# Post-LN block (RoPE cosine attention plus FP4 gated FFN) as one hand-synchronised, software-pipelined Bass kernel

A Trainium2 kernel in raw Bass, reviewed for correctness before it was run.

## The reference

~~~python
import numpy as np
import jax
import jax.numpy as jnp
def _softmax(x, axis=-1):
    return jax.nn.softmax(x, axis=axis)
def _gelu(x):
    return jax.nn.gelu(x, approximate=True)
def _silu(x):
    return jax.nn.silu(x)
def _sigmoid(x):
    return jax.nn.sigmoid(x)
def _layernorm(x, axis=-1, eps=1e-05):
    m = jnp.mean(x, axis=axis, keepdims=True)
    v = jnp.var(x, axis=axis, keepdims=True)
    return (x - m) / jnp.sqrt(v + eps)
def _scatter_add(tgt, idx, src, axis=0):
    return tgt.at[idx].add(src)
def _segment_sum(src, seg, n):
    return jax.ops.segment_sum(src, seg, n)
kernel_name = 'mk_seq_postln_d1_jaxref_r4_0025b4'
def setup_inputs(seed: int=0):
    np.random.seed(seed)
    _w = jnp.asarray
    def _L0_attn_setup():
        import jax, jax.numpy as jnp
        import numpy as np
        B, S, D = (2, 512, 256)
        H = 16
        HD = D // H
        SCALE = HD ** (-0.5)
        EPS = 1e-12
        def _rope_sin_cos(length, half, dtype):
            positions = jnp.arange(length, dtype=dtype)
            freqs = jnp.arange(half, dtype=dtype)
            inv_freq = 1.0 / 2500 ** (freqs / max(1, half))
            theta = jnp.einsum('s,f->sf', positions, inv_freq)
            return (jnp.sin(theta)[None, None], jnp.cos(theta)[None, None])
        def _rotate(x, sin, cos):
            x_even = x[..., 0::2]
            x_odd = x[..., 1::2]
            r_even = x_even * cos - x_odd * sin
            r_odd = x_even * sin + x_odd * cos
            return jnp.stack([r_even, r_odd], axis=-1).reshape(x.shape)
        key = jax.random.key(seed)
        k1, k2, k3 = jax.random.split(key, 3)
        tokens = jax.random.normal(k1, (B, S, D), dtype=jnp.float32)
        qkv_w = jax.random.normal(k2, (3 * D, D), dtype=jnp.float32) * D ** (-0.5)
        qkv_b = jnp.zeros((3 * D,), dtype=jnp.float32)
        out_w = jax.random.normal(k3, (D, D), dtype=jnp.float32) * D ** (-0.5)
        out_b = jnp.zeros((D,), dtype=jnp.float32)
        return {'tokens': tokens, 'qkv_w': qkv_w, 'qkv_b': qkv_b, 'out_w': out_w, 'out_b': out_b}
    _L0_attn_in = _L0_attn_setup()
    def _L0_ffn_setup():
        import jax, jax.numpy as jnp
        import numpy as np
        BLOCK = 16
        _GRID = jnp.array([0.0, 0.5, 1.0, 1.5, 2.0, 3.0, 4.0, 6.0], dtype=jnp.float32)
        _MID = jnp.array([0.25, 0.75, 1.25, 1.75, 2.5, 3.5, 5.0], dtype=jnp.float32)
        def fp4_quant_dequant(x):
            shape = x.shape
            xb = x.reshape(shape[:-1] + (shape[-1] // BLOCK, BLOCK))
            scale = jnp.max(jnp.abs(xb), axis=-1, keepdims=True) / 6.0
            scale = jnp.maximum(scale, jnp.float32(1e-12))
            xn = xb / scale
            idx = jnp.searchsorted(_MID, jnp.abs(xn))
            q = _GRID[idx] * jnp.sign(xn) * scale
            return q.reshape(shape)
        def fp4_linear(x, w):
            xq = fp4_quant_dequant(x)
            wq = fp4_quant_dequant(w)
            return jnp.einsum('bsk,nk->bsn', xq, wq)
        key = jax.random.key(seed)
        k1, k2, k3, k4 = jax.random.split(key, 4)
        H, I = (256, 704)
        x = jax.random.normal(k1, (4, 1024, H), dtype=jnp.float32)
        w_gate = jax.random.normal(k2, (I, H), dtype=jnp.float32) * 0.02
        w_up = jax.random.normal(k3, (I, H), dtype=jnp.float32) * 0.02
        w_down = jax.random.normal(k4, (H, I), dtype=jnp.float32) * 0.02
        return {'x': x, 'w_gate': w_gate, 'w_up': w_up, 'w_down': w_down}
    _L0_ffn_in = _L0_ffn_setup()
    _d = {'L0_attn_tokens': _L0_attn_in['tokens'], 'L0_attn_qkv_w': _L0_attn_in['qkv_w'], 'L0_attn_qkv_b': _L0_attn_in['qkv_b'], 'L0_attn_out_w': _L0_attn_in['out_w'], 'L0_attn_out_b': _L0_attn_in['out_b'], 'L0_ffn_w_gate': _L0_ffn_in['w_gate'], 'L0_ffn_w_up': _L0_ffn_in['w_up'], 'L0_ffn_w_down': _L0_ffn_in['w_down']}
    _x0 = _d['L0_attn_tokens']
    _d['L0_attn_tokens'] = jax.random.normal(jax.random.fold_in(jax.random.key(seed), 1), (8, 1024, 256), dtype=_x0.dtype)
    del _x0
    return _d
def reference(L0_attn_tokens, L0_attn_qkv_w, L0_attn_qkv_b, L0_attn_out_w, L0_attn_out_b, L0_ffn_w_gate, L0_ffn_w_up, L0_ffn_w_down):
    def _L0_attn_ref(tokens, qkv_w, qkv_b, out_w, out_b):
        import jax, jax.numpy as jnp
        import numpy as np
        B, S, D = (2, 512, 256)
        H = 16
        HD = D // H
        SCALE = HD ** (-0.5)
        EPS = 1e-12
        def _rope_sin_cos(length, half, dtype):
            positions = jnp.arange(length, dtype=dtype)
            freqs = jnp.arange(half, dtype=dtype)
            inv_freq = 1.0 / 2500 ** (freqs / max(1, half))
            theta = jnp.einsum('s,f->sf', positions, inv_freq)
            return (jnp.sin(theta)[None, None], jnp.cos(theta)[None, None])
        def _rotate(x, sin, cos):
            x_even = x[..., 0::2]
            x_odd = x[..., 1::2]
            r_even = x_even * cos - x_odd * sin
            r_odd = x_even * sin + x_odd * cos
            return jnp.stack([r_even, r_odd], axis=-1).reshape(x.shape)
        batch, length, _ = tokens.shape
        qkv = tokens @ qkv_w.T + qkv_b
        qkv = qkv.reshape(batch, length, 3, H, HD)
        qkv = jnp.transpose(qkv, (0, 3, 1, 2, 4))
        q, k, v = (qkv[..., 0, :], qkv[..., 1, :], qkv[..., 2, :])
        sin, cos = _rope_sin_cos(length, HD // 2, q.dtype)
        q = _rotate(q, sin, cos)
        k = _rotate(k, sin, cos)
        q = q / jnp.maximum(jnp.linalg.norm(q, axis=-1, keepdims=True), EPS)
        k = k / jnp.maximum(jnp.linalg.norm(k, axis=-1, keepdims=True), EPS)
        scores = jnp.einsum('bhqd,bhkd->bhqk', q, k) * SCALE
        attn = jax.nn.softmax(scores, axis=-1)
        out = jnp.einsum('bhqk,bhkd->bhqd', attn, v)
        out = jnp.transpose(out, (0, 2, 1, 3)).reshape(batch, length, D)
        return out @ out_w.T + out_b
    def _L0_ffn_ref(x, w_gate, w_up, w_down):
        import jax, jax.numpy as jnp
        import numpy as np
        BLOCK = 16
        _GRID = jnp.array([0.0, 0.5, 1.0, 1.5, 2.0, 3.0, 4.0, 6.0], dtype=jnp.float32)
        _MID = jnp.array([0.25, 0.75, 1.25, 1.75, 2.5, 3.5, 5.0], dtype=jnp.float32)
        def fp4_quant_dequant(x):
            shape = x.shape
            xb = x.reshape(shape[:-1] + (shape[-1] // BLOCK, BLOCK))
            scale = jnp.max(jnp.abs(xb), axis=-1, keepdims=True) / 6.0
            scale = jnp.maximum(scale, jnp.float32(1e-12))
            xn = xb / scale
            idx = jnp.searchsorted(_MID, jnp.abs(xn))
            q = _GRID[idx] * jnp.sign(xn) * scale
            return q.reshape(shape)
        def fp4_linear(x, w):
            xq = fp4_quant_dequant(x)
            wq = fp4_quant_dequant(w)
            return jnp.einsum('bsk,nk->bsn', xq, wq)
        gate = fp4_linear(x, w_gate)
        y = fp4_linear(x, w_up)
        h = jax.nn.silu(gate) * y
        return fp4_linear(h, w_down)
    x = L0_attn_tokens
    x = _layernorm(x + _L0_attn_ref(x, L0_attn_qkv_w, L0_attn_qkv_b, L0_attn_out_w, L0_attn_out_b), axis=-1)
    x = _layernorm(x + _L0_ffn_ref(x, L0_ffn_w_gate, L0_ffn_w_up, L0_ffn_w_down), axis=-1)
    return x
_drawn_inputs = setup_inputs
def setup_inputs(seed=0):
    import zlib
    import numpy as np
    out = dict(_drawn_inputs(seed))
    spreads = {'L0_attn_qkv_b': (0.0, 0.1), 'L0_attn_out_b': (0.0, 0.1)}
    factors = {}
    for name, (base, spread) in spreads.items():
        noise = np.random.default_rng([zlib.crc32(name.encode()), seed]).standard_normal(out[name].shape)
        drawn = base * np.exp(spread * noise) if base else spread * noise
        out[name] = jnp.asarray(drawn.astype(out[name].dtype))
    for name, factor in factors.items():
        out[name] = (out[name] * factor).astype(out[name].dtype)
    return out
~~~

## The kernel

A first version; none has passed the check yet.

The kernel runs QKV projection, rotary and normalised attention, output projection, layernorm, the FP4-quantised gated FFN and a second layernorm for 64 token tiles in a single pipeline. Seven stages run at fixed lags (`LAG`). Boundary units are unrolled and the steady stretches become `Fori` loops, with one counting semaphore per engine and stage. Queries and keys are split into fp16 high and low parts for near-fp32 scores. Softmax sums come from a ones block beside V, and the transposed attention output goes through a DRAM scratch before the output projection.

~~~python
from contextlib import ExitStack
import concourse.bass as bass
from concourse import mybir
ALU = mybir.AluOpType
ACT = mybir.ActivationFunctionType
AX_X = mybir.AxisListType.X
F32 = mybir.dt.float32
F16 = mybir.dt.float16
I32 = mybir.dt.int32
P = 128
FP4_BLOCK = 16
EXPONENT = 0x7F800000
SNAP = 1.5 * 2.0 ** 22
BELOW = 1.0 - 2.0 ** -24
QK_SCALE = 1024.0
LN_EPS = 1e-5
def attention_and_fp4_ffn(nc, x, xT, qkv_wT, qkv_b, out_wT, out_b, gate_up_w, down_w,
                          rope_cos, rope_sin, identity, out):
    D, TOKENS = xT.shape
    SEQ = rope_cos.shape[0]
    HD = rope_cos.shape[1]
    H = D // HD
    I = down_w.shape[1]
    DC = D // P
    IC = -(-I // P)
    HALF = I // 2
    KB = SEQ // P
    TILES = TOKENS // P
    PAIRS = H // 2
    GH = 4
    NQ = 512
    QH = SEQ // NQ
    UNITS = TILES
    assert (H // GH) * QH == KB and TOKENS // SEQ * KB == UNITS
    QN = 4 * HD
    NB_I, NB_D = I // FP4_BLOCK, D // FP4_BLOCK
    GU_TILES = 2 * I // P
    SM_SCALE = float(HD) ** -0.5 / QK_SCALE ** 2
    LAG = dict(a1=0, a2=1, prep=KB, attn=KB + 1, post=KB + 2, c1=2 * KB + 2, c2=2 * KB + 3)
    STEPS = UNITS + LAG["c2"]
    def active(u):
        return frozenset(s for s, lag in LAG.items() if 0 <= u - lag < UNITS)
    runs, u = [], 0
    while u < STEPS:
        v = u + 1
        begins = u == 0 or not active(u) <= active(u - 1) or (u > 1 and not active(u - 1) <= active(u - 2))
        if not begins:
            while v < STEPS and active(v) == active(u):
                v += 1
        runs.append((u, v))
        u = v
    with ExitStack() as ctx:
        def sb(name, shape, dt=F32):
            return ctx.enter_context(nc.sbuf_tensor(name, shape, dt))
        def sem(name):
            return ctx.enter_context(nc.semaphore(name))
        ident = sb("ident", [P, P])
        ident16 = sb("ident16", [P, P], F16)
        wqkv = sb("wqkv", [P, DC, 3 * D])
        wout = sb("wout", [P, DC, D])
        wgu = sb("wgu", [P, DC, 2 * I])
        wdn = sb("wdn", [P, IC, D])
        qkvb = sb("qkvb", [P, 3 * D])
        outb = sb("outb", [P, D])
        cosb = sb("cosb", [P, KB, HD])
        sinb = sb("sinb", [P, KB, HD])
        mhalf = sb("mhalf", [P, 2 * H])
        xT_s = sb("xT_s", [P, DC, P])
        qk = sb("qk", [P, 2 * D])
        sq = sb("sq", [P, 2 * D])
        rot_c = sb("rot_c", [P, 2 * D])
        rot_s = sb("rot_s", [P, 2 * D])
        ssq = sb("ssq", [P, 2 * H])
        rnorm = sb("rnorm", [P, 2 * H])
        qkn = sb("qkn", [P, 2 * H, HD])
        qk16 = sb("qk16", [P, 2 * H, 4, HD], F16)
        kT = sb("kT", [P, 2 * PAIRS, SEQ], F16)
        qT = sb("qT", [P, 2 * PAIRS, SEQ], F16)
        vbuf = sb("vbuf", [P, 2 * KB, D])
        qpad = sb("qpad", [P, 2 * GH * NQ], F16)
        vst = sb("vst", [P, KB, GH, 2 * HD])
        prob = sb("prob", [P, 2, GH, NQ])
        osb = sb("osb", [P, NQ])
        x_s = sb("x_s", [P, D])
        xb = sb("xb", [P, D])
        oraw = sb("oraw", [P, DC, P])
        osum = sb("osum", [P, DC, P])
        onT = sb("onT", [P, DC, P])
        y1 = sb("y1", [P, D])
        x1 = sb("x1", [P, D])
        x1res = sb("x1res", [P, D])
        xq = sb("xq", [P, D])
        xqT = sb("xqT", [P, DC, P])
        th = sb("th", [P, I])
        h = sb("h", [P, I])
        hq = sb("hq", [P, IC * P])
        hqT = sb("hqT", [P, IC, P])
        y2 = sb("y2", [P, D])
        o_s = sb("o_s", [P, D])
        am = sb("am", [P, NB_I])
        sc = sb("sc", [P, NB_I])
        ri = sb("ri", [P, NB_I])
        xn = sb("xn", [P, I])
        ex = sb("ex", [P, I])
        st1 = sb("st1", [P, 6])
        mv1 = sb("mv1", [P, 2])
        ve1 = sb("ve1", [P, 1])
        rs1 = sb("rs1", [P, 1])
        st2 = sb("st2", [P, 6])
        mv2 = sb("mv2", [P, 2])
        ve2 = sb("ve2", [P, 1])
        rs2 = sb("rs2", [P, 1])
        scores = ctx.enter_context(nc.psum_tensor("scores", [P, 2, 2, NQ], F32))
        pv = ctx.enter_context(nc.psum_tensor("pv", [P, NQ], F32))
        bank = [ctx.enter_context(nc.psum_tensor(f"bank{i}", [P, 512], F32)) for i in range(3)]
        BA, BC0, BC1 = bank
        oS = nc.dram_tensor("attn_outT", [TOKENS // SEQ * H * 2 * HD, SEQ], F32).ap()
        ORDER = {
            "pe_a1": ["qk", "v"],
            "pe_a2": ["qT", "kT"],
            "pe_sc": [f"s{j}{p}" for j in range(KB) for p in range(2)],
            "pe_pv": [f"o{j}" for j in range(KB)],
            "pe_c1": ["attn_out", "xT"],
            "pe_c2": ["g0", "u0", "g1", "u1", "hTa", "hTb", "down"],
            "act_a1": ["square"],
            "act_a2": ["hi_q", "hi_k", "qT"],
            "act_exp": [f"e{j}{p}" for j in range(KB) for p in range(2)],
            "act_post": ["osb"],
            "act_c1": ["xqT"],
            "act_c2": ["th0", "th1", "hTa", "hTb"],
            "vec_a1": ["qk", "v", "rot_s", "ssq"],
            "vec_a2": ["norm", "kT"],
            "vec_prep": ["qpad0", "qpad1"],
                        "vec_c1": ["recip", "onT", "y", "stats", "aggr", "x1"] + [f"quant{i}" for i in range(9)],
            "vec_c2": ["s0", "h0", "s1", "h1"] + [f"quant{i}" for i in range(9)] + ["y", "stats", "aggr", "out"],
            "pool_a1": ["rot_c", "rot", "clamp", "rnorm"],
            "pool_a2": ["lo_q", "lo_k"],
            "pool_attn": ["v_head", "v_tail"],
            "pool_c1": ["xb", "veps", "rstd"],
            "pool_c2": ["x1res", "veps", "rstd"],
        }
        S = {name: sem(name) for name in ORDER}
        def at(name, step, i):
            return len(ORDER[name]) * i + ORDER[name].index(step) + 1
        def wait(eng, name, step, i):
            if not isinstance(i, int) or i >= 0:
                eng.wait_ge(S[name], at(name, step, i))
        d_const = sem("d_const")
        d_setup = sem("d_setup")
        d_xT = sem("d_xT")
        d_x = sem("d_x")
        d_oraw = sem("d_oraw")
        d_osb = sem("d_osb")
        d_out = sem("d_out")
        su_vec, su_pe, su_act, su_pool = sem("su_vec"), sem("su_pe"), sem("su_act"), sem("su_pool")
        N_ORAW = 2 * DC
        def tile_columns(buf, t):
            return buf[:, bass.ds(((t // KB) % 2) * PAIRS, PAIRS), bass.ds((t % KB) * P, P)]
        block = ctx.enter_context(nc.Block())
        def steps(eng, unit):
            for first, end in runs:
                if end - first == 1:
                    unit(first, active(first))
                else:
                    with eng.Fori(first, end) as u:
                        unit(u, active(first))
        @block.sync
        def _(sp):
            for dst, src in ((ident[:], identity), (wqkv[:], qkv_wT.rearrange("(c p) n -> p c n", p=P)),
                             (wout[:], out_wT.rearrange("(c p) n -> p c n", p=P)),
                             (qkvb[:], qkv_b.partition_broadcast(P)), (outb[:], out_b.partition_broadcast(P)),
                             (cosb[:], rope_cos.rearrange("(t p) d -> p t d", p=P)),
                             (sinb[:], rope_sin.rearrange("(t p) d -> p t d", p=P))):
                sp.dma_start(dst, src).then_inc(d_const, 16)
            for i in range(GU_TILES):
                if i:
                    sp.wait_ge(su_vec, 1 + 9 * i)
                sp.dma_start(x1[:], gate_up_w[i * P:(i + 1) * P, :]).then_inc(d_setup, 16)
            for i in range(DC):
                if i:
                    sp.wait_ge(su_vec, 1 + 9 * (GU_TILES + i))
                sp.dma_start(h[:], down_w[i * P:(i + 1) * P, :]).then_inc(d_setup, 16)
            def unit(u, on_):
                if "a1" in on_:
                    t = u - LAG["a1"]
                    wait(sp, "pe_a1", "v", t - 1)
                    sp.dma_start(xT_s[:], xT[:, bass.ds(t * P, P)].rearrange("(c p) n -> p c n", p=P))\
                      .then_inc(d_xT, 16)
                if "c1" in on_:
                    t = u - LAG["c1"]
                    wait(sp, "pool_c1", "xb", t - 1)
                    sp.dma_start(x_s[:], x[bass.ds(t * P, P), :]).then_inc(d_x, 16)
                    wait(sp, "vec_c1", "onT", t - 1)
                    sp.wait_ge(d_osb, 16 * (t + KB))
                    head = oS[:, bass.ds((t % KB) * P, P)].rearrange("(c h r) n -> c h r n", h=PAIRS, r=2 * HD)
                    for c in range(DC):
                        group = bass.ds((t // KB) * DC + c, 1)
                        sp.dma_start(oraw[:, c, :], head[group, :, 0:HD, :]).then_inc(d_oraw, 16)
                        sp.dma_start(osum[:, c, :], head[group, :, HD:2 * HD, :]).then_inc(d_oraw, 16)
                if "post" in on_:
                    a = u - LAG["post"]
                    wait(sp, "act_post", "osb", a)
                    row = (a // QH) * (GH * 2 * HD)
                    sp.dma_start(oS[bass.ds(row, P), bass.ds((a % QH) * NQ, NQ)], osb[:]).then_inc(d_osb, 16)
                if "c2" in on_:
                    t = u - LAG["c2"]
                    wait(sp, "vec_c2", "out", t)
                    sp.dma_start(out[bass.ds(t * P, P), :], o_s[:]).then_inc(d_out, 16)
            steps(sp, unit)
            sp.wait_ge(d_out, 16 * TILES)
            sp.wait_ge(d_osb, 16 * UNITS)
        @block.tensor
        def _(pe):
            pe.wait_ge(d_const, 16 * 7)
            for i in range(GU_TILES):
                pe.wait_ge(su_vec, 1 + 9 * (i + 1))
                if i:
                    pe.wait_ge(su_act, i)
                for c in range(DC):
                    last = pe.transpose(BC0[:, c * P:(c + 1) * P], xq[:, c * P:(c + 1) * P], ident[:])
                last.then_inc(su_pe, 1)
            for i in range(DC):
                pe.wait_ge(su_vec, 1 + 9 * (GU_TILES + i + 1))
                pe.wait_ge(su_act, GU_TILES + 2 * i)
                for c in range(4):
                    last = pe.transpose(BC0[:, c * P:(c + 1) * P], hq[:, c * P:(c + 1) * P], ident[:])
                last.then_inc(su_pe, 1)
                for c in range(4, IC):
                    last = pe.transpose(BC1[:, (c - 4) * P:(c - 3) * P], hq[:, c * P:(c + 1) * P], ident[:])
                last.then_inc(su_pe, 1)
            pe.wait_ge(su_act, GU_TILES + 2 * DC)
            pe.wait_ge(su_vec, 1 + 9 * (GU_TILES + DC) + 1)
            pe.wait_ge(su_pool, 2)
            def unit(u, on_):
                ta1, ta2 = u - LAG["a1"], u - LAG["a2"]
                a = u - LAG["attn"]
                tc1, tc2 = u - LAG["c1"], u - LAG["c2"]
                if "attn" in on_:
                    k_base = ((a // QH) % KB) * (2 * SEQ)
                    q_base = (a % 2) * (GH * NQ)
                    if not isinstance(a, int):
                        k_base, q_base = pe.snap(k_base), pe.snap(q_base)
                k_flat = kT[:].rearrange("p h n -> p (h n)")
                def score(j):
                    if j == 0:
                        wait(pe, "vec_prep", "qpad1", a)
                    for p in range(2):
                        wait(pe, "act_exp", f"e{(j - 1) % KB}{p}", a if j else a - 1)
                        for ab in range(2):
                            last = pe.matmul(scores[:, p, ab, :],
                                             k_flat[:, bass.ds(k_base + (p * SEQ + j * P), P)],
                                             qpad[:, bass.ds(q_base + (2 * p + ab) * NQ, NQ)],
                                             start=True, stop=True)
                        last.then_inc(S["pe_sc"], 1)
                def output(j, a):
                    if j == 0:
                        wait(pe, "pool_attn", "v_head", a)
                        wait(pe, "act_post", "osb", a - 1)
                    if j == KB - 1:
                        wait(pe, "pool_attn", "v_tail", a)
                    wait(pe, "act_exp", f"e{j}1", a)
                    for hh in range(GH):
                        r = 2 * HD * hh
                        last = pe.matmul(pv[r:r + 2 * HD, :], vst[:, j, hh, :], prob[:, j % 2, hh, :],
                                         start=j == 0, stop=j == KB - 1, tile_position=(0, r))
                    last.then_inc(S["pe_pv"], 1)
                def project(out_, lhsT, rhs, s, chunks, step):
                    for c in range(chunks):
                        last = pe.matmul(out_, lhsT[:, c, :], rhs[:, c, :], start=c == 0, stop=c == chunks - 1)
                    last.then_inc(S[s], 1)
                def gate_up(i):
                    if i == 0:
                        wait(pe, "act_c1", "xqT", tc2)
                        wait(pe, "vec_c2", "y", tc2 - 1)
                    else:
                        wait(pe, "vec_c2", "s0", tc2)
                    project(BC0[:, 0:HALF], xqT, wgu[:, :, i * HALF:(i + 1) * HALF], "pe_c2", DC, "g")
                    if i:
                        wait(pe, "vec_c2", "h0", tc2)
                    project(BC1[:, 0:HALF], xqT, wgu[:, :, I + i * HALF:I + (i + 1) * HALF], "pe_c2", DC, "u")
                def h_transposes():
                    wait(pe, "vec_c2", "quant8", tc2)
                    for c in range(4):
                        last = pe.transpose(BC1[:, c * P:(c + 1) * P], hq[:, c * P:(c + 1) * P], ident[:])
                    last.then_inc(S["pe_c2"], 1)
                    if "c1" in on_:
                        wait(pe, "vec_c1", "y", tc1)
                    for c in range(4, IC):
                        last = pe.transpose(BC0[:, (c - 4) * P:(c - 3) * P], hq[:, c * P:(c + 1) * P], ident[:])
                    last.then_inc(S["pe_c2"], 1)
                def qk_transposes(which):
                    if which == 0:
                        wait(pe, "pool_a2", "lo_k", ta2)
                        wait(pe, "act_a2", "hi_k", ta2)
                        if "a1" in on_:
                            wait(pe, "vec_a1", "v", ta1)
                        else:
                            wait(pe, "vec_a2", "kT", ta2 - 1)
                    else:
                        wait(pe, "act_a2", "qT", ta2)
                    flat = qk16[:].rearrange("p h f d -> p (h f d)")
                    view = BA[:].bitcast(F16)
                    for p in range(PAIRS):
                        c = (which * PAIRS + p) * P
                        last = pe.transpose(view[:, p * P:(p + 1) * P], flat[:, c:c + P], ident16[:])
                    last.then_inc(S["pe_a2"], 1)
                def aux(slot):
                    if slot in (0, 1) and "c2" in on_:
                        gate_up(slot)
                    if slot == 2 and "a1" in on_:
                        pe.wait_ge(d_xT, 16 * (ta1 + 1))
                        wait(pe, "vec_a2", "kT", ta2 - 1)
                        project(BA[:, 0:2 * D], xT_s, wqkv[:, :, 0:2 * D], "pe_a1", DC, "qk")
                    if slot == 3 and "a1" in on_:
                        wait(pe, "vec_a1", "qk", ta1)
                        project(BA[:, 0:D], xT_s, wqkv[:, :, 2 * D:3 * D], "pe_a1", DC, "v")
                    if slot == 3 and "c1" in on_:
                        wait(pe, "vec_c1", "onT", tc1)
                        if "c2" in on_:
                            wait(pe, "vec_c2", "s1", tc2)
                        project(BC0[:, 0:D], onT, wout, "pe_c1", DC, "attn_out")
                    if slot == 4 and "a2" in on_:
                        qk_transposes(0)
                    if slot == 5 and "a2" in on_:
                        qk_transposes(1)
                    if slot == 5 and "c2" in on_:
                        h_transposes()
                    if slot == 6 and "c2" in on_:
                        wait(pe, "act_c2", "hTb", tc2)
                        project(BC1[:, 0:D], hqT, wdn, "pe_c2", IC, "down")
                    if slot == 7 and "c1" in on_:
                        wait(pe, "vec_c1", "quant8", tc1)
                        if "c2" in on_:
                            wait(pe, "act_c2", "hTb", tc2)
                        for c in range(DC):
                            last = pe.transpose(BC0[:, c * P:(c + 1) * P], xq[:, c * P:(c + 1) * P], ident[:])
                        last.then_inc(S["pe_c1"], 1)
                for j in range(KB):
                    if "attn" in on_:
                        score(j)
                    aux(j)
                    if j == 0 and "post" in on_:
                        output(KB - 1, u - LAG["post"])
                    if j > 0 and "attn" in on_:
                        output(j - 1, a)
            steps(pe, unit)
        @block.scalar
        def _(act):
            for i in range(GU_TILES):
                act.wait_ge(su_pe, i + 1)
                act.activation(wgu[:, :, i * P:(i + 1) * P],
                               BC0[:, 0:D].rearrange("p (c n) -> p c n", c=DC), ACT.Copy).then_inc(su_act, 1)
            for i in range(DC):
                act.wait_ge(su_pe, GU_TILES + 2 * i + 1)
                act.activation(wdn[:, 0:4, i * P:(i + 1) * P],
                               BC0[:].rearrange("p (c n) -> p c n", c=4), ACT.Copy).then_inc(su_act, 1)
                act.wait_ge(su_pe, GU_TILES + 2 * i + 2)
                act.activation(wdn[:, 4:IC, i * P:(i + 1) * P],
                               BC1[:, 0:(IC - 4) * P].rearrange("p (c n) -> p c n", c=IC - 4), ACT.Copy)\
                   .then_inc(su_act, 1)
            def unit(u, on_):
                ta1, ta2 = u - LAG["a1"], u - LAG["a2"]
                a, ap = u - LAG["attn"], u - LAG["post"]
                tc1, tc2 = u - LAG["c1"], u - LAG["c2"]
                def exps(j):
                    if "attn" not in on_:
                        return
                    wait(act, "pe_pv", f"o{(j - 2) % KB}", a if j >= 2 else a - 1)
                    for p in range(2):
                        wait(act, "pe_sc", f"s{j}{p}", a)
                        act.activation(prob[:, j % 2, 2 * p:2 * p + 2, :], scores[:, p, :, :], ACT.Exp,
                                       scale=SM_SCALE).then_inc(S["act_exp"], 1)
                def tanh(i):
                    if "c2" in on_:
                        wait(act, "pe_c2", f"g{i}", tc2)
                        wait(act, "vec_c2", "s1", tc2 - 1)
                        act.activation(th[:, i * HALF:(i + 1) * HALF], BC0[:, 0:HALF], ACT.Tanh, scale=0.5)\
                           .then_inc(S["act_c2"], 1)
                exps(0)
                tanh(0)
                if "post" in on_:
                    wait(act, "pe_pv", f"o{KB - 1}", ap)
                    if not isinstance(ap, int) or ap > 0:
                        act.wait_ge(d_osb, 16 * ap)
                    act.activation(osb[:], pv[:], ACT.Copy).then_inc(S["act_post"], 1)
                exps(1)
                tanh(1)
                if "a2" in on_:
                    wait(act, "vec_a2", "norm", ta2)
                    wait(act, "pe_a2", "kT", ta2 - 1)
                    for which in range(2):
                        heads = slice(which * H, (which + 1) * H)
                        dst = qk16[:, heads, 0::2, :] if which == 0 else qk16[:, heads, 0:2, :]
                        act.activation(dst, qkn[:, heads, None, :].broadcast_to([P, H, 2, HD]), ACT.Copy)\
                           .then_inc(S["act_a2"], 1)
                exps(2)
                exps(3)
                if "a1" in on_:
                    wait(act, "vec_a1", "qk", ta1)
                    wait(act, "vec_a1", "ssq", ta1 - 1)
                    act.activation(sq[:], qk[:], ACT.Square).then_inc(S["act_a1"], 1)
                exps(4)
                if "a2" in on_:
                    wait(act, "pe_a2", "qT", ta2)
                    if "prep" in on_:
                        wait(act, "vec_prep", "qpad1", u - LAG["prep"] - 1)
                    act.activation(tile_columns(qT, ta2), BA[:].bitcast(F16).rearrange("p (h n) -> p h n", h=PAIRS), ACT.Copy)\
                       .then_inc(S["act_a2"], 1)
                exps(5)
                if "c2" in on_:
                    wait(act, "pe_c2", "hTa", tc2)
                    act.activation(hqT[:, 0:4, :], BC1[:].rearrange("p (c n) -> p c n", c=4), ACT.Copy)\
                       .then_inc(S["act_c2"], 1)
                    wait(act, "pe_c2", "hTb", tc2)
                    act.activation(hqT[:, 4:IC, :], BC0[:, 0:(IC - 4) * P].rearrange("p (c n) -> p c n", c=IC - 4),
                                   ACT.Copy).then_inc(S["act_c2"], 1)
                exps(6)
                exps(7)
                if "c1" in on_:
                    wait(act, "pe_c1", "xT", tc1)
                    act.activation(xqT[:], BC0[:, 0:D].rearrange("p (c n) -> p c n", c=DC), ACT.Copy)\
                       .then_inc(S["act_c1"], 1)
            steps(act, unit)
        @block.vector
        def _(dve):
            def quantize(src, n, dst, floor, chain):
                nb = n // FP4_BLOCK
                blocks = lambda t: t.rearrange("p (b k) -> p b k", k=FP4_BLOCK)
                wide = lambda t: t[:, 0:nb, None].broadcast_to([P, nb, FP4_BLOCK])
                v, e = xn[:, 0:n], ex[:, 0:n]
                chain(lambda: dve.tensor_reduce(am[:, 0:nb], blocks(src), AX_X, ALU.max,
                                                apply_absolute_value=True))
                chain(lambda: dve.tensor_scalar(sc[:, 0:nb], am[:, 0:nb], 1.0 / 6.0, floor, ALU.mult, ALU.max))
                chain(lambda: dve.reciprocal(ri[:, 0:nb], sc[:, 0:nb]))
                chain(lambda: dve.tensor_tensor(blocks(v), blocks(src), wide(ri), ALU.mult))
                chain(lambda: dve.tensor_scalar(e.bitcast(I32), v.bitcast(I32), EXPONENT, None, ALU.bitwise_and))
                chain(lambda: dve.tensor_scalar(e, e, 1.0, SNAP, ALU.max, ALU.mult))
                chain(lambda: dve.scalar_tensor_tensor(v, v, BELOW, e, ALU.mult, ALU.add))
                chain(lambda: dve.tensor_tensor(v, v, e, ALU.subtract))
                chain(lambda: dve.tensor_tensor(blocks(dst), blocks(v), wide(sc), ALU.mult))
            dve.memset(hq[:, I:IC * P], 0.0).then_inc(su_vec, 1)
            done = 1
            def setup_chain(op):
                nonlocal done
                dve.wait_ge(su_vec, done)
                op().then_inc(su_vec, 1)
                done += 1
            for i in range(GU_TILES):
                dve.wait_ge(d_setup, 16 * (i + 1))
                if i:
                    dve.wait_ge(su_pe, i)
                quantize(x1[:], D, xq[:], 1e-12, setup_chain)
            for i in range(DC):
                dve.wait_ge(d_setup, 16 * (GU_TILES + i + 1))
                if i:
                    dve.wait_ge(su_pe, GU_TILES + 2 * i)
                quantize(h[:], I, hq[:, 0:I], 1e-12, setup_chain)
            dve.wait_ge(su_vec, done)
            dve.wait_ge(d_const, 16 * 7)
            dve.tensor_copy(ident16[:], ident[:]).then_inc(su_vec, 1)
            dve.wait_ge(su_pool, 2)
            dve.wait_ge(su_vec, done + 1)
            dve.wait_ge(su_pe, GU_TILES + 2 * DC)
            def unit(u, on_):
                ta1, ta2 = u - LAG["a1"], u - LAG["a2"]
                a, ap, pr = u - LAG["attn"], u - LAG["post"], u - LAG["prep"]
                tc1, tc2 = u - LAG["c1"], u - LAG["c2"]
                def chained(name, i):
                    count = [0]
                    def chain(op, after=None):
                        k = count[0]
                        steps_ = ORDER[name]
                        if k:
                            wait(dve, name, steps_[k - 1], i)
                        op().then_inc(S[name], 1)
                        count[0] += 1
                    return chain
                c1, c2 = chained("vec_c1", tc1), chained("vec_c2", tc2)
                if "a2" in on_:
                    wait(dve, "pool_a1", "rnorm", ta2)
                    wait(dve, "pool_a2", "lo_k", ta2 - 1)
                    dve.tensor_tensor(qkn[:], rot_c[:].rearrange("p (h d) -> p h d", d=HD),
                                      rnorm[:, :, None].broadcast_to([P, 2 * H, HD]), ALU.mult)\
                       .then_inc(S["vec_a2"], 1)
                if "c1" in on_:
                    dve.wait_ge(d_oraw, 16 * N_ORAW * (tc1 + 1))
                    c1(lambda: dve.reciprocal(osum[:], osum[:]))
                    wait(dve, "pe_c1", "attn_out", tc1 - 1)
                    c1(lambda: dve.tensor_tensor(onT[:], oraw[:], osum[:], ALU.mult))
                if "c2" in on_:
                    for i in range(2):
                        cols = slice(i * HALF, (i + 1) * HALF)
                        wait(dve, "act_c2", f"th{i}", tc2)
                        c2(lambda: dve.scalar_tensor_tensor(h[:, cols], th[:, cols], 1.0, BC0[:, 0:HALF],
                                                            ALU.add, ALU.mult))
                        wait(dve, "pe_c2", f"u{i}", tc2)
                        c2(lambda: dve.tensor_tensor(h[:, cols], h[:, cols], BC1[:, 0:HALF], ALU.mult))
                    wait(dve, "pe_c2", "hTb", tc2 - 1)
                if "a1" in on_:
                    wait(dve, "pe_a1", "qk", ta1)
                    wait(dve, "pool_a1", "rot_c", ta1 - 1)
                    wait(dve, "vec_a1", "rot_s", ta1 - 1)
                    wait(dve, "act_a1", "square", ta1 - 1)
                    dve.tensor_tensor(qk[:], BA[:, 0:2 * D], qkvb[:, 0:2 * D], ALU.add).then_inc(S["vec_a1"], 1)
                if "c2" in on_:
                    quantize(h[:], I, hq[:, 0:I], 2e-12, c2)
                if "a1" in on_:
                    wait(dve, "pe_a1", "v", ta1)
                    if "attn" in on_:
                        wait(dve, "pool_attn", "v_tail", a)
                    dve.tensor_tensor(vbuf[:, bass.ds(ta1 % (2 * KB), 1), :], BA[:, None, 0:D],
                                      qkvb[:, None, 2 * D:3 * D], ALU.add)\
                       .then_inc(S["vec_a1"], 1)
                if "c1" in on_:
                    wait(dve, "pe_c1", "attn_out", tc1)
                    wait(dve, "pool_c1", "xb", tc1)
                    c1(lambda: dve.tensor_tensor(y1[:], BC0[:, 0:D], xb[:], ALU.add))
                    c1(lambda: dve.bn_stats(st1[:], y1[:]))
                    c1(lambda: dve.bn_aggr(mv1[:], st1[:]))
                if "a1" in on_:
                    wait(dve, "pool_a1", "rnorm", ta1 - 1)
                    wait(dve, "vec_a1", "qk", ta1)
                    swapped = qk[:].rearrange("p (h d e) -> p h d e", d=HD // 2, e=2)[:, :, :, ::-1]
                    table = sinb[:, bass.ds(ta1 % KB, 1), :].rearrange("p o (d e) -> p o d e", e=2)\
                        .broadcast_to([P, 2 * H, HD // 2, 2])
                    dve.tensor_tensor(rot_s[:].rearrange("p (h d e) -> p h d e", d=HD // 2, e=2), swapped, table,
                                      ALU.mult).then_inc(S["vec_a1"], 1)
                    wait(dve, "act_a1", "square", ta1)
                    dve.tensor_reduce(ssq[:], sq[:].rearrange("p (h d) -> p h d", d=HD), AX_X, ALU.add)\
                       .then_inc(S["vec_a1"], 1)
                if "c1" in on_:
                    wait(dve, "pool_c1", "rstd", tc1)
                    wait(dve, "pool_c2", "x1res", tc1 - 1)
                    c1(lambda: dve.tensor_scalar(x1[:], y1[:], mv1[:, 0:1], rs1[:], ALU.subtract, ALU.mult))
                    wait(dve, "pe_c1", "xT", tc1 - 1)
                    if "c2" in on_:
                        wait(dve, "vec_c2", "quant8", tc2)
                    quantize(x1[:], D, xq[:], 1e-12, c1)
                if "a2" in on_:
                    wait(dve, "pe_a2", "kT", ta2)
                    if "attn" in on_:
                        wait(dve, "pe_sc", f"s{KB - 1}1", a - 1)
                    dve.tensor_copy(tile_columns(kT, ta2),
                                    BA[:].bitcast(F16).rearrange("p (h n) -> p h n", h=PAIRS))\
                       .then_inc(S["vec_a2"], 1)
                if "c2" in on_:
                    wait(dve, "pe_c2", "down", tc2)
                    wait(dve, "pool_c2", "x1res", tc2)
                    c2(lambda: dve.scalar_tensor_tensor(y2[:], BC1[:, 0:D], 0.5, x1res[:], ALU.mult, ALU.add))
                    c2(lambda: dve.bn_stats(st2[:], y2[:]))
                    c2(lambda: dve.bn_aggr(mv2[:], st2[:]))
                if "prep" in on_:
                    if "a2" in on_:
                        wait(dve, "act_a2", "qT", ta2)
                    wait(dve, "pe_sc", f"s{KB - 1}1", pr - 2)
                    d0 = (pr % 2) * (GH * NQ)
                    for ab in range(2):
                        rows = slice(ab * QN, (ab + 1) * QN)
                        src = qT[rows, bass.ds(((pr // QH) % KB) * 2, 2), bass.ds((pr % QH) * NQ, NQ)]
                        dst = qpad[rows, bass.ds(d0, GH * NQ)].rearrange("p (t b n) -> p t b n", t=2, b=2)[:, :, ab, :]
                        dve.tensor_copy(dst, src).then_inc(S["vec_prep"], 1)
                if "c2" in on_:
                    wait(dve, "pool_c2", "rstd", tc2)
                    if not isinstance(tc2, int) or tc2 > 0:
                        dve.wait_ge(d_out, 16 * tc2)
                    c2(lambda: dve.tensor_scalar(o_s[:], y2[:], mv2[:, 0:1], rs2[:], ALU.subtract, ALU.mult))
            steps(dve, unit)
        @block.gpsimd
        def _(pool):
            pool.memset(qpad[:], 0.0).then_inc(su_pool, 1)
            pool.memset(vst[:], 1.0).then_inc(su_pool, 1)
            pool.memset(mhalf[:], -0.5).then_inc(su_pool, 1)
            pool.wait_ge(su_pool, 3)
            pool.wait_ge(d_const, 16 * 7)
            def unit(u, on_):
                ta1, ta2 = u - LAG["a1"], u - LAG["a2"]
                a = u - LAG["attn"]
                tc1, tc2 = u - LAG["c1"], u - LAG["c2"]
                if "attn" in on_:
                    wait(pool, "vec_a1", "v", (a // KB) * KB + KB - 1)
                    wait(pool, "pe_pv", f"o{KB - 2}", a - 1)
                    pool.tensor_copy(vst[:, 0:KB - 1, :, 0:HD], v_blocks(a, 0, KB - 1)).then_inc(S["pool_attn"], 1)
                if "c2" in on_:
                    wait(pool, "vec_c1", "x1", tc2)
                    wait(pool, "vec_c2", "y", tc2 - 1)
                    pool.tensor_scalar(x1res[:], x1[:], 1.0, None, ALU.mult).then_inc(S["pool_c2"], 1)
                if "attn" in on_:
                    wait(pool, "pe_pv", f"o{KB - 1}", a - 1)
                    pool.tensor_copy(vst[:, KB - 1:KB, :, 0:HD], v_blocks(a, KB - 1, 1)).then_inc(S["pool_attn"], 1)
                if "c1" in on_:
                    pool.wait_ge(d_x, 16 * (tc1 + 1))
                    wait(pool, "vec_c1", "y", tc1 - 1)
                    pool.tensor_tensor(xb[:], x_s[:], outb[:], ALU.add).then_inc(S["pool_c1"], 1)
                if "a2" in on_:
                    for which in range(2):
                        wait(pool, "act_a2", f"hi_{'qk'[which]}", ta2)
                        heads = slice(which * H, (which + 1) * H)
                        dst = qk16[:, heads, 1::2, :] if which == 0 else qk16[:, heads, 2:4, :]
                        hi = qk16[:, heads, 0::2, :] if which == 0 else qk16[:, heads, 0:2, :]
                        pool.tensor_tensor(dst, qkn[:, heads, None, :].broadcast_to([P, H, 2, HD]), hi,
                                           ALU.subtract).then_inc(S["pool_a2"], 1)
                if "a1" in on_:
                    wait(pool, "vec_a1", "qk", ta1)
                    wait(pool, "vec_a2", "norm", ta1 - 1)
                    table = cosb[:, bass.ds(ta1 % KB, 1), :].broadcast_to([P, 2 * H, HD])
                    view = rot_c[:].rearrange("p (h d) -> p h d", d=HD)
                    pool.tensor_tensor(view, qk[:].rearrange("p (h d) -> p h d", d=HD), table, ALU.mult)\
                        .then_inc(S["pool_a1"], 1)
                    wait(pool, "pool_a1", "rot_c", ta1)
                    wait(pool, "vec_a1", "rot_s", ta1)
                    pool.tensor_tensor(rot_c[:], rot_c[:], rot_s[:], ALU.add).then_inc(S["pool_a1"], 1)
                if "c1" in on_:
                    wait(pool, "vec_c1", "aggr", tc1)
                    pool.tensor_scalar(ve1[:], mv1[:, 1:2], LN_EPS, None, ALU.add).then_inc(S["pool_c1"], 1)
                    wait(pool, "pool_c1", "veps", tc1)
                    pool.tensor_tensor(rs1[:], ve1[:], mhalf[:, 0:1], ALU.pow).then_inc(S["pool_c1"], 1)
                if "a1" in on_:
                    wait(pool, "vec_a1", "ssq", ta1)
                    pool.tensor_scalar(ssq[:], ssq[:], 1e-24, None, ALU.max).then_inc(S["pool_a1"], 1)
                    wait(pool, "pool_a1", "clamp", ta1)
                    pool.tensor_tensor(rnorm[:], ssq[:], mhalf[:], ALU.pow).then_inc(S["pool_a1"], 1)
                if "c2" in on_:
                    wait(pool, "vec_c2", "aggr", tc2)
                    pool.tensor_scalar(ve2[:], mv2[:, 1:2], LN_EPS, None, ALU.add).then_inc(S["pool_c2"], 1)
                    wait(pool, "pool_c2", "veps", tc2)
                    pool.tensor_tensor(rs2[:], ve2[:], mhalf[:, 0:1], ALU.pow).then_inc(S["pool_c2"], 1)
            def v_blocks(a, first, n):
                return vbuf[:, bass.ds(((a // KB) % 2) * KB + first, n),
                            bass.ds(((a // QH) % (H // GH)) * (GH * HD), GH * HD)]\
                    .rearrange("p k (h d) -> p k h d", d=HD)
            steps(pool, unit)
def kernel(L0_attn_tokens, L0_attn_qkv_w, L0_attn_qkv_b, L0_attn_out_w, L0_attn_out_b,
           L0_ffn_w_gate, L0_ffn_w_up, L0_ffn_w_down):
    import numpy as np
    import concourse.bacc as bacc
    from concourse.bass_utils import run_bass_kernel_spmd
    B, SEQ, D = L0_attn_tokens.shape
    HD = 16
    inv_freq = (np.float32(1.0) / np.float32(2500) ** (np.arange(HD // 2, dtype=np.float32) / np.float32(HD // 2)))
    theta = (np.arange(SEQ, dtype=np.float32)[:, None] * inv_freq.astype(np.float32)[None, :]).astype(np.float32)
    cos = np.repeat(np.cos(theta.astype(np.float64)), 2, axis=1) * QK_SCALE
    sin = np.stack([-np.sin(theta.astype(np.float64)), np.sin(theta.astype(np.float64))], axis=-1).reshape(SEQ, HD)
    sin = sin * QK_SCALE
    arrays = {
        "x": np.ascontiguousarray(L0_attn_tokens).reshape(B * SEQ, D),
        "xT": np.ascontiguousarray(np.asarray(L0_attn_tokens).reshape(B * SEQ, D).T),
        "qkv_wT": np.ascontiguousarray(np.asarray(L0_attn_qkv_w).T),
        "qkv_b": np.asarray(L0_attn_qkv_b),
        "out_wT": np.ascontiguousarray(np.asarray(L0_attn_out_w).T),
        "out_b": np.asarray(L0_attn_out_b),
        "gate_up_w": np.concatenate([np.asarray(L0_ffn_w_gate), np.asarray(L0_ffn_w_up)], axis=0),
        "down_w": np.ascontiguousarray(L0_ffn_w_down),
        "rope_cos": np.ascontiguousarray(cos.astype(np.float32)),
        "rope_sin": np.ascontiguousarray(sin.astype(np.float32)),
        "identity": np.eye(P, dtype=np.float32),
    }
    nc = bacc.Bacc("TRN2", target_bir_lowering=False, num_devices=1)
    args = [nc.dram_tensor(f"in_{n}", a.shape, mybir.dt.from_np(a.dtype), kind="ExternalInput").ap()
            for n, a in arrays.items()]
    res = nc.dram_tensor("out", (B * SEQ, D), F32, kind="ExternalOutput").ap()
    attention_and_fp4_ffn(nc, *args, res)
    got = run_bass_kernel_spmd(nc, [{f"in_{n}": a for n, a in arrays.items()}], core_ids=[0])
    return got.results[0]["out"].reshape(B, SEQ, D)
~~~

## The check

The check is the build for the chip, then a run in the instruction-level simulator with its race detector on. The run must end, and the outputs must be finite and agree with the reference within bounds. The ways it can end:

A. it passes
B. a data race: two accesses to the same memory (SBUF, PSUM or DRAM) that nothing orders, a PSUM bank conflict among them
C. a semaphore race: a wait that different increments can meet, or an increment or clear that is not ordered with a wait and can change what the wait sees
D. deadlock or hang: instructions wait on each other for ever, whether the build finds the cycle, the simulator stops, or the run times out
E. NaN or inf turns up in an output or on the way
F. wrong values: finite, but they differ from the reference by more than the check allows
G. a read of memory that was never written or still holds another tile's data, or an access out of bounds
H. the build refuses the kernel: no space, an operand or instruction that the hardware rules do not allow, or a check of the builder such as low-precision accumulation
I. the chip stops the program with an error

## The review, before the run

**Numbers.** KB=8, UNITS=64, GU_TILES=11. The lags are a1=0, a2=1, prep=8, attn=9, post=10, c1=18, c2=19, so STEPS=83. `runs` ends with (21,64), (64,65), (65,72), (72,73), (73,74), (74,82), (82,83).

**Space.** SBUF comes to about 190 KB per partition. PSUM is 4+1+3 = 8 banks. There are 33 semaphores. All of these fit.

**Least trusted: the DRAM scratch hand-off on the sync engine.** Stage c1 executes `sp.wait_ge(d_osb, 16 * (t + KB))` for every t from 0 to 63.
- The only increments of `d_osb` come from the `post` stage: one DMA of 16 per unit, 64 units, so the total is 1024.
- While `post` is active, t + KB = u − 10, which is the number of posts issued by earlier units. The wait is then satisfiable.
- At u=74, t=56, and the wait is for 1024, which is reached exactly.
- At u=75, t=57, and the wait is for 16·65 = 1040. Nothing can supply it, because `post` ended at u=73.
- There is no clamp and no branch on `"post" in on_`. The sync engine stops in the (74,82) loop, and DVE then waits for ever at `d_oraw`. Tiles 57 to 63 never get past c1.
- The data needs only (t//KB+1)·KB posts, which never exceeds 64.

**Doubtful earlier: BA at u=1.** PE slot 2 overwrites BA after `wait(pe, "vec_a2", "kT", ta2 - 1)`.
- From u=2 this also covers DVE's read of V from the previous unit, since `kT` follows `v` in DVE order.
- At u=1 the index is −1, so the wait is skipped. The only other wait is `d_xT`, whose DMA waited for PE's `v`, not DVE's.
- DVE's `v` read of tile 0 is therefore unordered with PE's `qk` write of tile 1. A DMA latency separates them in time, but a strict happens-before detector could object.

**Doubtful earlier: `d_setup`.** The first `h` load is issued with no wait, directly behind the eleventh `x1` load, and both increment `d_setup`. DVE's wait for 176 could in principle be met partly by the wrong DMA. The Trainium skill's "DMA: Bandwidth & Descriptors" page says completion is not FIFO per issuing engine. The outcome depends on how the detector treats two DMAs of one queue.

**Checked and found ordered**
- BC0: g0, g1, attn_out, hTb, xT are guarded in turn by `s0`, `s1`, `y`, `hTb` and next unit's `xqT`.
- BC1: u0, u1, hTa, down are guarded by `h0`, `quant8`, `hTb` and `y` of the previous tile.
- `scores` waits on the previous exp of the same p. `pv` waits on `osb`, and its four heads use separate quadrants.
- `prob` waits on o(j−2). `vst` waits on o6 and o7. `qpad` waits on scores of pr−2.
- `kT`, `qT` and `vbuf` are double-buffered by batch, and the waits cover batch b−2.
- The quantiser scratch shared by c1 and c2 is ordered by `quant8` one way and the xT → xqT → g0 → th0 chain the other.
- Every `ORDER` list matches its emitted increments: 15 for vec_c1, 17 for vec_c2.
- `hq` padding is zeroed, and `vst` and `qpad` are preset.

**Numerics.** Scores lie within ±0.25, so exp needs no max subtraction. The snap constant gives steps 0.5/1/2, and `BELOW` sends ties down as the reference does. The doubled h is undone by 0.5 and the 2e-12 floor.

**Builder risk.** The `oraw` DMA pairs a [1,8,16,128] source with a [128,128] destination. The reversed `::-1` view and the Pool `pow` also rely on builder support.

**Judgement.** The tail wait cannot be satisfied under any timing. The two earlier suspicions depend on detector strictness.

Chances: A 1%, B 22%, C 15%, D 50%, E 1%, F 2%, G 1%, H 7%, I 1%.

Forecast: D

## The result

The version failed with a semaphore race.

~~~text
SemaphoreRace: DVE (I-4319) waits for semaphore $123 d_setup >= 176, which can be met by SP (I-79) (incremented it to 176) and also by SP (I-80) (incremented it to 192): on hardware the wait may pass after either.
~~~

## The repair

A later version passed the same check. Against the failing version:

~~~diff
--- before.py
+++ after.py
@@ -65,6 +65,8 @@
         cosb = sb("cosb", [P, KB, HD])
         sinb = sb("sinb", [P, KB, HD])
         mhalf = sb("mhalf", [P, 2 * H])
+        ones = sb("ones", [P, D])
+        epsb = sb("epsb", [P, 1])
         xT_s = sb("xT_s", [P, DC, P])
         qk = sb("qk", [P, 2 * D])
         sq = sb("sq", [P, 2 * D])
@@ -102,6 +104,7 @@
         ri = sb("ri", [P, NB_I])
         xn = sb("xn", [P, I])
         ex = sb("ex", [P, I])
+        carrier = sb("carrier", [P, 1])
         st1 = sb("st1", [P, 6])
         mv1 = sb("mv1", [P, 2])
         ve1 = sb("ve1", [P, 1])
@@ -128,12 +131,12 @@
             "act_post": ["osb"],
             "act_c1": ["xqT"],
             "act_c2": ["th0", "th1", "hTa", "hTb"],
-            "vec_a1": ["qk", "v", "rot_s", "ssq"],
+            "vec_a1": ["qk", "v", "rot_s", "ssq", "clamp"],
             "vec_a2": ["norm", "kT"],
             "vec_prep": ["qpad0", "qpad1"],
                         "vec_c1": ["recip", "onT", "y", "stats", "aggr", "x1"] + [f"quant{i}" for i in range(9)],
             "vec_c2": ["s0", "h0", "s1", "h1"] + [f"quant{i}" for i in range(9)] + ["y", "stats", "aggr", "out"],
-            "pool_a1": ["rot_c", "rot", "clamp", "rnorm"],
+            "pool_a1": ["rot_c", "rot", "rnorm"],
             "pool_a2": ["lo_q", "lo_k"],
             "pool_attn": ["v_head", "v_tail"],
             "pool_c1": ["xb", "veps", "rstd"],
@@ -147,12 +150,14 @@
                 eng.wait_ge(S[name], at(name, step, i))
         d_const = sem("d_const")
         d_setup = sem("d_setup")
+        d_down = sem("d_down")
         d_xT = sem("d_xT")
         d_x = sem("d_x")
         d_oraw = sem("d_oraw")
         d_osb = sem("d_osb")
         d_out = sem("d_out")
         su_vec, su_pe, su_act, su_pool = sem("su_vec"), sem("su_pe"), sem("su_act"), sem("su_pool")
+        N_CONST = 7
         N_ORAW = 2 * DC
         def tile_columns(buf, t):
             return buf[:, bass.ds(((t // KB) % 2) * PAIRS, PAIRS), bass.ds((t % KB) * P, P)]
@@ -179,7 +184,7 @@
             for i in range(DC):
                 if i:
                     sp.wait_ge(su_vec, 1 + 9 * (GU_TILES + i))
-                sp.dma_start(h[:], down_w[i * P:(i + 1) * P, :]).then_inc(d_setup, 16)
+                sp.dma_start(h[:], down_w[i * P:(i + 1) * P, :]).then_inc(d_down, 16)
             def unit(u, on_):
                 if "a1" in on_:
                     t = u - LAG["a1"]
@@ -191,7 +196,7 @@
                     wait(sp, "pool_c1", "xb", t - 1)
                     sp.dma_start(x_s[:], x[bass.ds(t * P, P), :]).then_inc(d_x, 16)
                     wait(sp, "vec_c1", "onT", t - 1)
-                    sp.wait_ge(d_osb, 16 * (t + KB))
+                    sp.wait_ge(d_osb, (t // KB) * (16 * KB) + 16 * KB)
                     head = oS[:, bass.ds((t % KB) * P, P)].rearrange("(c h r) n -> c h r n", h=PAIRS, r=2 * HD)
                     for c in range(DC):
                         group = bass.ds((t // KB) * DC + c, 1)
@@ -211,7 +216,7 @@
             sp.wait_ge(d_osb, 16 * UNITS)
         @block.tensor
         def _(pe):
-            pe.wait_ge(d_const, 16 * 7)
+            pe.wait_ge(d_const, 16 * N_CONST)
             for i in range(GU_TILES):
                 pe.wait_ge(su_vec, 1 + 9 * (i + 1))
                 if i:
@@ -309,6 +314,7 @@
                         gate_up(slot)
                     if slot == 2 and "a1" in on_:
                         pe.wait_ge(d_xT, 16 * (ta1 + 1))
+                        wait(pe, "vec_a1", "v", ta1 - 1)
                         wait(pe, "vec_a2", "kT", ta2 - 1)
                         project(BA[:, 0:2 * D], xT_s, wqkv[:, :, 0:2 * D], "pe_a1", DC, "qk")
                     if slot == 3 and "a1" in on_:
@@ -451,12 +457,12 @@
                     dve.wait_ge(su_pe, i)
                 quantize(x1[:], D, xq[:], 1e-12, setup_chain)
             for i in range(DC):
-                dve.wait_ge(d_setup, 16 * (GU_TILES + i + 1))
+                dve.wait_ge(d_down, 16 * (i + 1))
                 if i:
                     dve.wait_ge(su_pe, GU_TILES + 2 * i)
                 quantize(h[:], I, hq[:, 0:I], 1e-12, setup_chain)
             dve.wait_ge(su_vec, done)
-            dve.wait_ge(d_const, 16 * 7)
+            dve.wait_ge(d_const, 16 * N_CONST)
             dve.tensor_copy(ident16[:], ident[:]).then_inc(su_vec, 1)
             dve.wait_ge(su_pool, 2)
             dve.wait_ge(su_vec, done + 1)
@@ -467,11 +473,12 @@
                 tc1, tc2 = u - LAG["c1"], u - LAG["c2"]
                 def chained(name, i):
                     count = [0]
-                    def chain(op, after=None):
+                    def chain(op, alone=False):
                         k = count[0]
-                        steps_ = ORDER[name]
                         if k:
-                            wait(dve, name, steps_[k - 1], i)
+                            wait(dve, name, ORDER[name][k - 1], i)
+                        if alone:
+                            dve.memset(carrier[:], 0.0)
                         op().then_inc(S[name], 1)
                         count[0] += 1
                     return chain
@@ -516,7 +523,7 @@
                     wait(dve, "pool_c1", "xb", tc1)
                     c1(lambda: dve.tensor_tensor(y1[:], BC0[:, 0:D], xb[:], ALU.add))
                     c1(lambda: dve.bn_stats(st1[:], y1[:]))
-                    c1(lambda: dve.bn_aggr(mv1[:], st1[:]))
+                    c1(lambda: dve.bn_aggr(mv1[:], st1[:]), alone=True)
                 if "a1" in on_:
                     wait(dve, "pool_a1", "rnorm", ta1 - 1)
                     wait(dve, "vec_a1", "qk", ta1)
@@ -528,6 +535,8 @@
                     wait(dve, "act_a1", "square", ta1)
                     dve.tensor_reduce(ssq[:], sq[:].rearrange("p (h d) -> p h d", d=HD), AX_X, ALU.add)\
                        .then_inc(S["vec_a1"], 1)
+                    wait(dve, "vec_a1", "ssq", ta1)
+                    dve.tensor_scalar(ssq[:], ssq[:], 1e-24, None, ALU.max).then_inc(S["vec_a1"], 1)
                 if "c1" in on_:
                     wait(dve, "pool_c1", "rstd", tc1)
                     wait(dve, "pool_c2", "x1res", tc1 - 1)
@@ -548,7 +557,7 @@
                     wait(dve, "pool_c2", "x1res", tc2)
                     c2(lambda: dve.scalar_tensor_tensor(y2[:], BC1[:, 0:D], 0.5, x1res[:], ALU.mult, ALU.add))
                     c2(lambda: dve.bn_stats(st2[:], y2[:]))
-                    c2(lambda: dve.bn_aggr(mv2[:], st2[:]))
+                    c2(lambda: dve.bn_aggr(mv2[:], st2[:]), alone=True)
                 if "prep" in on_:
                     if "a2" in on_:
                         wait(dve, "act_a2", "qT", ta2)
@@ -570,8 +579,10 @@
             pool.memset(qpad[:], 0.0).then_inc(su_pool, 1)
             pool.memset(vst[:], 1.0).then_inc(su_pool, 1)
             pool.memset(mhalf[:], -0.5).then_inc(su_pool, 1)
-            pool.wait_ge(su_pool, 3)
-            pool.wait_ge(d_const, 16 * 7)
+            pool.memset(ones[:], 1.0).then_inc(su_pool, 1)
+            pool.memset(epsb[:], LN_EPS).then_inc(su_pool, 1)
+            pool.wait_ge(su_pool, 5)
+            pool.wait_ge(d_const, 16 * N_CONST)
             def unit(u, on_):
                 ta1, ta2 = u - LAG["a1"], u - LAG["a2"]
                 a = u - LAG["attn"]
@@ -583,7 +594,7 @@
                 if "c2" in on_:
                     wait(pool, "vec_c1", "x1", tc2)
                     wait(pool, "vec_c2", "y", tc2 - 1)
-                    pool.tensor_scalar(x1res[:], x1[:], 1.0, None, ALU.mult).then_inc(S["pool_c2"], 1)
+                    pool.tensor_tensor(x1res[:], x1[:], ones[:], ALU.mult).then_inc(S["pool_c2"], 1)
                 if "attn" in on_:
                     wait(pool, "pe_pv", f"o{KB - 1}", a - 1)
                     pool.tensor_copy(vst[:, KB - 1:KB, :, 0:HD], v_blocks(a, KB - 1, 1)).then_inc(S["pool_attn"], 1)
@@ -611,17 +622,15 @@
                     pool.tensor_tensor(rot_c[:], rot_c[:], rot_s[:], ALU.add).then_inc(S["pool_a1"], 1)
                 if "c1" in on_:
                     wait(pool, "vec_c1", "aggr", tc1)
-                    pool.tensor_scalar(ve1[:], mv1[:, 1:2], LN_EPS, None, ALU.add).then_inc(S["pool_c1"], 1)
+                    pool.tensor_tensor(ve1[:], mv1[:, 1:2], epsb[:], ALU.add).then_inc(S["pool_c1"], 1)
                     wait(pool, "pool_c1", "veps", tc1)
                     pool.tensor_tensor(rs1[:], ve1[:], mhalf[:, 0:1], ALU.pow).then_inc(S["pool_c1"], 1)
                 if "a1" in on_:
-                    wait(pool, "vec_a1", "ssq", ta1)
-                    pool.tensor_scalar(ssq[:], ssq[:], 1e-24, None, ALU.max).then_inc(S["pool_a1"], 1)
-                    wait(pool, "pool_a1", "clamp", ta1)
+                    wait(pool, "vec_a1", "clamp", ta1)
                     pool.tensor_tensor(rnorm[:], ssq[:], mhalf[:], ALU.pow).then_inc(S["pool_a1"], 1)
                 if "c2" in on_:
                     wait(pool, "vec_c2", "aggr", tc2)
-                    pool.tensor_scalar(ve2[:], mv2[:, 1:2], LN_EPS, None, ALU.add).then_inc(S["pool_c2"], 1)
+                    pool.tensor_tensor(ve2[:], mv2[:, 1:2], epsb[:], ALU.add).then_inc(S["pool_c2"], 1)
                     wait(pool, "pool_c2", "veps", tc2)
                     pool.tensor_tensor(rs2[:], ve2[:], mhalf[:, 0:1], ALU.pow).then_inc(S["pool_c2"], 1)
             def v_blocks(a, first, n):
~~~

## Which parts matter

Each of these was run through the same check:

- only the part of the repair at lines 68 to 131 (from `xT_s = sb("xT_s", [P, DC, P])`) of the failing version: failed with a semaphore race, as before
- only the part of the repair at lines 136 to 182 (from `"pool_a1": ["rot_c", "rot", "clamp", "rnorm"],`) of the failing version: was refused by the build ("ValueError: 'clamp' is not in list /   line 165, in steps: unit(first, active(first)) /   line 622, in unit: wait(pool, "pool_a1", "clamp", ta1)")
- the repair without its part at lines 194 to 312 (from `sp.wait_ge(d_osb, 16 * (t + KB))`) of the failing version: failed with a data race ("PsumBankConflict: PSUM bank conflict (core 0): PE WRITE(bank0) and the earlier DVE READ(bank0) both use PSUM bank 5, partitions 0-31, and nothing orders them: the earlier instruction is DVE instruction #121 and engine PE is only synchronized with DVE instructions through #120. Two engines may not access one 2048-byte PSUM bank within the same 32-partition quadrant at the same time, reads included and whether or not their bytes overlap (here partitions 0-127 on DVE and 0-127 on PE): the bank is one single-ported RAM per partition and the hardware does not")
- the repair without its part at lines 531 to 574 (from `if "c1" in on_:`) of the failing version: deadlocked ("DeadlockException: Deadlock detected! / simulate(): machine quiescent with 19 timeline(s) still parked — deadlock: /   core 0 I-3045: parked on SemWait { wait: SyncWait { sync_type: semaphore, id: 113, ant_name: Some("vec_a2"), wait_mode: sem_ge_imm, wait_value: Some(1), wait_reg: None }, receive_overhead_ns: 8 }")
- the repair without its part at lines 586 to 624 (from `pool.tensor_scalar(x1res[:], x1[:], 1.0, None, ALU.mult).then_inc(S["p`) of the failing version: was refused by the build ("ValueError: 'clamp' is not in list /   line 168, in steps: unit(first, active(first)) /   line 631, in unit: wait(pool, "pool_a1", "clamp", ta1)")

## Why

**The fault.** Two loops on the sync engine raise one semaphore. The first sends eleven loads into `x1`. Each one after the first is held by `sp.wait_ge(su_vec, 1 + 9 * i)`, so the next load starts only after DVE has quantised the previous tile. The second loop sends the `down_w` loads into `h`, but its gate is under `if i:`. The first `h` load therefore has no wait, and SP issues it directly behind the eleventh `x1` load. Both carry `.then_inc(d_setup, 16)`.

On DVE, the last trip of the first loop (i=10) runs `dve.wait_ge(d_setup, 16 * (i + 1))`, which is 176. Ten loads have raised the count to 160. The eleventh `x1` load adds 16 and reaches 176, and the first `h` load adds 16 and reaches 192. Nothing makes SP hold the second until DVE has passed 176. That is the message: the wait "can be met by SP (I-79) (incremented it to 176) and also by SP (I-80) (incremented it to 192)".

The earlier waits, 16 to 160, are safe because only one load is in flight at each. The wait for 192 needs all twelve loads, and the second `h` load waits for `su_vec` 1 + 9·12 = 109.

**What removes it.** Three edits work together: the new `d_down = sem("d_down")`, `.then_inc(d_down, 16)` on the `h` loads, and `dve.wait_ge(d_down, 16 * (i + 1))`. After them, 176 on `d_setup` can come only from the eleven `x1` loads. The existing `su_vec` gates keep one load in flight per semaphore. This is a cure: the wait now proves that the `x1` data has landed. The early `h` load keeps its overlap, and it writes a different buffer.

No run isolates these three edits. The part at lines 136 to 182 alone, which holds the first two, was refused over `'clamp' is not in list`. That they remove the race follows from the code and from the whole repair passing. Gating the first `h` load with `sp.wait_ge(su_vec, 1 + 9 * GU_TILES)` should also do it (not run).

**Other faults in the same version.** The repair without lines 194 to 312 failed on PSUM bank 5, where PE was synchronised only through DVE #120. Counting DVE instructions from 1: one memset, 13·9 = 117 quantiser steps and the `ident16` copy make 119. Unit 0's `qk` is then #120 and its `v` is #121. So tile 0's `v` read of `BA` was unordered with PE's next write there. At u=1, `wait(pe, "vec_a2", "kT", ta2 - 1)` has index −1 and is skipped. The added `wait(pe, "vec_a1", "v", ta1 - 1)` orders the two.

The same part changes the `d_osb` wait. By arithmetic, `16 * (t + KB)` asks for 1040 at t=57, while the posts give 1024. The run stopped at the bank conflict, so that hang is not run.

**Unrelated to the message.** These are `ones`, `epsb`, `carrier`, `N_CONST`, the Pool `tensor_scalar` replacements and the move of `clamp` to DVE. The deadlock without lines 531 to 574 is made by the half repair. In unit 0 Pool waits for `clamp`, value 5, but DVE emits only four `vec_a1` increments. At the start of unit 1 DVE waits for Pool's `rnorm`, before its first `vec_a2` increment and its next `vec_a1` one. Why these edits were made is not settled by the runs.

## On a chip

It could do harm. The Trainium skill's "DMA: Bandwidth & Descriptors" page says that when two DMAs in flight share a semaphore, the later one's early engine completions can fill the earlier one's count, and reports stale partitions measured on trn2. By the code, DVE could then quantise some `x1` rows still holding the previous weight tile, giving wrong `wgu` columns with no error; no chip run is shown.

## The review in hindsight

The review named the cause but chose D. It wrote that the first `h` load "is issued with no wait, directly behind the eleventh `x1` load, and both increment `d_setup`", gave the value 176, and cited the right page. It then let go: "The outcome depends on how the detector treats two DMAs of one queue."

That step took it as open whether sharing a queue orders the two. The page it cited already says that completion is not FIFO per issuing engine, and that two DMAs in flight should not share a semaphore. With no wait between the two `sp.dma_start` calls, the race was a fact of the code.

The second slip was in ranking. "The tail wait cannot be satisfied under any timing" may be true, but that wait lies at u=75. The `d_setup` wait is in setup, before any unit runs, and the question was how the version fails first. Code order put the semaphore race ahead of both other suspects.

Its `BA` suspicion at u=1 was also right, as the run without lines 194 to 312 shows. Its `d_osb` arithmetic holds by the code and was repaired, though no run reached it.

## What to carry to other kernels

Where two load loops raise one semaphore, check the seam: the first load of the second loop often has no gate because its `if i:` skips it. For each DMA wait, ask whether a DMA on that semaphore which the awaited value does not count can be issued before the waiter passes and while a counted one is still in flight; if so, give each load in flight its own semaphore or gate the later one. Waits indexed `t - 1` need the same look at their first active trip, where a negative index drops the wait. When several faults are in sight, rank them by where they occur in execution, not only by how certain each is.
